# A change to a kernel

A Trainium2 kernel in raw Bass. Each change is traced through the code before it is run; then its result is given, and at the end why.

## The inputs

From the reference program:

~~~python
kernel_name = 'mk_vit_tower_postln_d1_tok_img256_r4_4946d8'
~~~

The reference program's inputs, by name, type and shape:

~~~text
x: float32 [32, 64, 64, 1]
L0_tok_p_w: float32 [3, 32]
L0_tok_p_b: float32 [32]
L0_tok_fw1: float32 [4, 32, 32, 12, 12, 2]
L0_tok_fw2: float32 [4, 32, 32, 12, 12, 2]
L0_tok_w_w: float32 [4, 32, 32]
L0_tok_w_b: float32 [4, 32]
L0_tok_bn_g: float32 [4, 32]
L0_tok_bn_b: float32 [4, 32]
L0_tok_q_w: float32 [32, 1]
L0_tok_q_b: float32 [1]
L0_attn_Wq: float32 [4, 64, 64]
L0_attn_Wk: float32 [4, 64, 64]
L0_attn_Wv: float32 [4, 64, 64]
L0_attn_Wo: float32 [4, 64, 64]
L0_attn_bo: float32 [4, 64]
L0_attn_ln1_g: float32 [4, 64]
L0_attn_ln1_b: float32 [4, 64]
L0_attn_W1: float32 [4, 64, 256]
L0_attn_b1: float32 [4, 256]
L0_attn_W2: float32 [4, 256, 64]
L0_attn_b2: float32 [4, 64]
L0_attn_ln2_g: float32 [4, 64]
L0_attn_ln2_b: float32 [4, 64]
L0_ffn_sW1: float32 [64, 64]
L0_ffn_sb1: float32 [64]
L0_ffn_sW2: float32 [64, 128]
L0_ffn_sb2: float32 [128]
L0_ffn_sW3: float32 [128, 64]
L0_ffn_sb3: float32 [64]
L0_ffn_eW1: float32 [4, 64, 128]
L0_ffn_eb1: float32 [4, 128]
L0_ffn_eW2: float32 [4, 128, 64]
L0_ffn_eb2: float32 [4, 64]
L0_ffn_eW3: float32 [4, 64, 64]
L0_ffn_eb3: float32 [4, 64]
L0_ffn_gW: float32 [64, 4]
L0_ffn_gb: float32 [4]
~~~

## The kernel

This version passes the check below. Parts that the changes do not touch are left out, as marked.

~~~python
import itertools
import numpy as np
import concourse.bass as bass
from concourse import mybir
from contextlib import ExitStack
LAYERS = 4
BATCH = 32
S = 64
CH = 32
MODES = 12
Q = 32
P = 128
# ... lines 13 to 61 left out
        for par in range(2):
# ... lines 63 to 91 left out
        both = np.einsum("jk,m->jkm", wave_x @ fx, wave_y @ fy)
# ... lines 93 to 108 left out
        pair, par = ky // 2, ky % 2
# ... lines 110 to 121 left out
        for part in range(4):
# ... lines 123 to 159 left out
def tower_kernel(nc, pixels, turned, weights, lift_rows, modes, table, grid, grid_spectra, tower_out):
# ... lines 161 to 166 left out
    KYP = MODES // 2
# ... lines 168 to 172 left out
    with ExitStack() as ctx:
        def sb(name, shape):
            return ctx.enter_context(nc.sbuf_tensor(name, shape, f32))
        def sem(name):
            return ctx.enter_context(nc.semaphore(name))
# ... lines 178 to 189 left out
        ps = ctx.enter_context(nc.psum_tensor("ps", [P, 4096], f32))
# ... lines 191 to 206 left out
        G = [A[:, 2048 * i:2048 * (i + 1)] for i in range(4)]
# ... lines 208 to 222 left out
        def bank(i, n=1):
            return ps[:, 512 * i:512 * (i + n)]
# ... lines 225 to 280 left out
        s_out = sem("s_out")
# ... lines 282 to 286 left out
        def _(sp):
# ... lines 288 to 317 left out
            sp.dma_start(kept_table, grid[:, GRID_ALL + L_TURNED:]).then_inc(s_out, 16)
            sp.wait_ge(s_out, 16)
# ... lines 320 to 322 left out
        def _(pool):
            def negate(l, ky):
                pool.wait_ge(s_rload[ky], 16 * (l + 1))
                nc.gpsimd.tensor_scalar(W[ky][:, :, 0:CH], W[ky][:, :, 0:CH], sign, 0.0, ALU.mult, ALU.add).then_inc(s_rky, 1)
# ... lines 327 to 331 left out
        def _(act):
            act.wait_ge(s_lift, 3)
            nc.scalar.copy(l_spec, bank(1)[:, 0:MODES * PAIRS]).then_inc(s_lspec, 1)
            scale, bias = small[:, 0:1], small[:, 1:2]
            for l in range(L):
                def relu(n):
                    pair = Vk[:, :, P * n:P * (n + 1)]
                    nc.scalar.activation(pair, pair, ACT.Relu, bias=bias, scale=scale).then_inc(s_relu, 1)
# ... lines 340 to 353 left out
                if l == L - 1:
# ... lines 355 to 369 left out
                    nc.scalar.activation(small[:, 10:11], small[:, 9:10], ACT.Sqrt).then_inc(s_sqrt, 1)
                    act.wait_ge(s_one, 1)
                    nc.scalar.copy(z_one[:, 0:384], bank(0)[:, 0:384]).then_inc(s_onea, 1)
                    act.wait_ge(s_oney, 1)
                    nc.scalar.copy(g_one[:, 0:512], bank(2)).then_inc(s_ga, 1)
                    act.wait_ge(s_pbias, 1)
                    act.wait_ge(s_u0, 1)
                    nc.scalar.activation(u_out[:, 0:512], bank(4), ACT.Identity, bias=small[:, 14:15], scale=1.0).then_inc(s_ua, 1)
                    break
                for q in range(OCT):
                    for r in range(4):
                        for h in range(2):
                            act.wait_ge(s_U, 2 * (UNITS * l + 4 * q + r) + h + 1)
                            nc.scalar.activation(Vm[:, 2 * h:2 * h + 2, r, 512 * q:512 * (q + 1)],
                                                 bank(half_of_u(q, r) + 2 * h, 2).rearrange("p (m n) -> p m n", m=2),
                                                 ACT.Identity, bias=w_bias[l]).then_inc(s_V, 1)
                act.wait_ge(s_bn, 3 * l + 3)
                nc.scalar.activation(small[:, 10:11], small[:, 9:10], ACT.Sqrt).then_inc(s_sqrt, 1)
        @block.vector
        def _(dve):
            chain = [0]
            def link(ins):
                chain[0] += 1
                ins.then_inc(s_chain, 1)
                dve.wait_ge(s_chain, chain[0])
            nc.vector.memset(ps[:, :], 0.0).then_inc(s_zero, 1)
# ... lines 396 to 408 left out
            def lifted(k):
# ... lines 410 to 412 left out
                for ky in range(2 * k, 2 * k + 2):
                    view = MZ[:, 512 * ky:512 * (ky + 1)].rearrange("p (i s) -> p i s", s=Q)
                    fixed = l_fixed[:, Q * ky:Q * (ky + 1)].unsqueeze(1).broadcast_to([P, PAIRS, Q])
                    nc.vector.scalar_tensor_tensor(out=view, in0=view, scalar=lift_col[:, 0:1], in1=fixed,
                                                   op0=ALU.mult, op1=ALU.add).then_inc(s_min, 1)
            for l in range(L):
# ... lines 419 to 450 left out
                if l == L - 1:
# ... lines 452 to 455 left out
                    for k in range(KYP):
# ... lines 457 to 467 left out
                        if k == 0:
# ... lines 469 to 473 left out
                            nc.vector.reduce_sum(tally[:, C_MEAN + 1:C_MEAN + 2], MZ[:, 0:32], mybir.AxisListType.X).then_inc(s_Z, 1)
# ... lines 475 to 480 left out
                    nc.vector.reduce_sum(small[:, 3:4], weighed[:, C_MEAN:C_ALL], mybir.AxisListType.X).then_inc(s_bn, 2)
# ... lines 482 to 490 left out
                    nc.vector.tensor_tensor(small[:, 15:16], small[:, 0:1], q_gain, ALU.mult).then_inc(s_p, 1)
                    dve.wait_ge(s_p, 1)
                    nc.vector.tensor_scalar(m_spectra, last_t[:, L_SPECTRA:L_SPECTRA + 48], small[:, 15:16], None,
                                            ALU.mult).then_inc(s_masks, 1)
                    dve.wait_ge(s_wp, 1)
                    link(nc.vector.tensor_copy(small[:, 17:18], bank(7)[:, 0:1]))
                    nc.vector.tensor_scalar(m_pixels, last_t[:, L_PIXELS:L_PIXELS + 256], small[:, 17:18], None,
                                            ALU.mult).then_inc(s_masks, 1)
                    link(nc.vector.tensor_tensor(small[:, 12:13], small[:, 0:1], small[:, 6:7], ALU.mult))
                    link(nc.vector.tensor_tensor(small[:, 12:13], bn_bias[l], small[:, 12:13], ALU.add))
                    nc.vector.tensor_tensor(small[:, 16:17], small[:, 12:13], q_gain, ALU.mult).then_inc(s_p, 1)
# ... lines 502 to 549 left out
                nc.vector.tensor_tensor(small[:, 4:5], small[:, 7:8], small[:, 7:8], ALU.mult).then_inc(s_bn, 1)
# ... lines 551 to 555 left out
                nc.vector.scalar_tensor_tensor(out=small[:, 1:2], in0=small[:, 0:1], scalar=small[:, 5:6], in1=bn_bias[l],
                                               op0=ALU.mult, op1=ALU.add).then_inc(s_norm, 1)
                dve.wait_ge(s_norm, l + 1)
        @block.tensor
        def _(pe):
            pe.wait_ge(s_zero, 1)
            pe.wait_ge(s_const, 96)
            nc.tensor.matmul(bank(2)[:, 0:P].rearrange("p (b c) -> p b c", b=4), lift,
                             conv_w[0].unsqueeze(1).broadcast_to([P, 4, CH]), start=True, stop=True).then_inc(s_lift, 1)
# ... lines 565 to 574 left out
            for l in range(L):
                layout = l % 2
                def forward_y(u):
# ... lines 578 to 580 left out
                    for yh in range(2):
                        for j in range(4):
                            for i in range(4):
                                rows = slice(Q * i, Q * (i + 1))
                                last = nc.tensor.matmul(bank(i)[Q * j:Q * (j + 1), :].rearrange("p (s k c) -> p s k c", s=2, k=8),
                                                        fwd_y[rows, Q * yh:Q * (yh + 1)],
                                                        T3[rows, j // 2, yh, slots, 8 * (j % 2):8 * (j % 2) + 8, :],
                                                        start=yh == 0, stop=yh == 1, tile_position=(Q * i, Q * j))
# ... lines 589 to 598 left out
                def convolve(m):
# ... lines 600 to 602 left out
                    for j in range(4):
                        for ii in range(2):
                            rows = slice(Q * (2 * (m % 2) + ii), Q * (2 * (m % 2) + ii + 1))
                            last = nc.tensor.matmul(bank(6 + ii)[Q * j:Q * (j + 1), :].rearrange("p (k n) -> p k n", k=4), conv_w[l][rows, :],
                                                    Vk[rows, 4 * j:4 * (j + 1), P * n:P * (n + 1)], start=True, stop=True,
                                                    tile_position=(rows.start, Q * j))
# ... lines 609 to 636 left out
                def grid_of(quad):
                    at = 512 * half_of_x(quad) + P * KYP
                    nc.tensor.matmul(ps[:, at:at + P], lift_w[0:64, :], grid_x[0:64, :], start=True, stop=True, tile_position=(0, 0))
                def inverse_x(quad, ks):
                    base = half_of_x(quad)
                    for k in ks:
                        for par in range(2):
                            rows = slice(64 * par, 64 * (par + 1))
                            at = 512 * (base + 2 * par) + P * k
                            last = nc.tensor.matmul(ps[:, at:at + P], MZ[rows, 1024 * k + P * quad:1024 * k + P * (quad + 1)],
                                                    inv_x[layout][rows, :], start=True, stop=True, tile_position=(64 * par, 0))
# ... lines 648 to 652 left out
                for k in range(KYP):
# ... lines 654 to 661 left out
                    for kx in range(MODES):
                        for par in range(2):
                            for kxh in range(2):
                                rows = slice(64 * kxh, 64 * (kxh + 1))
# ... lines 666 to 668 left out
                                last = nc.tensor.matmul(out.rearrange("p (i b) -> p i b", b=2),
                                                        W[ky][rows, kx, :], src, start=True, stop=True, tile_position=(64 * kxh, 64 * par))
# ... lines 671 to 673 left out
                    if l == L - 1:
# ... lines 675 to 677 left out
                        for par in range(2):
                            for kxh in range(2):
                                for ri in range(2):
                                    rows = slice(Q * (2 * kxh + ri), Q * (2 * kxh + ri + 1))
                                    at = Q * (2 * par + ri)
                                    ky = 2 * k + par
                                    src = MZ[rows, 512 * ky:512 * (ky + 1)].rearrange("p (i k b) -> p k i b", i=PAIRS, b=2)[:, 0:MODES]
                                    last = nc.tensor.matmul(bank(4 + kxh)[at:at + Q, 0:384].rearrange("p (k i b) -> p k i b", i=PAIRS, b=2),
                                                            conv_w[l][rows, :], src, start=True, stop=True, tile_position=(rows.start, at))
# ... lines 687 to 689 left out
                def unit(q, r):
                    base = half_of_u(q, r)
                    kernel, depth, back = (conv_w[l], Q, inv_y) if l else (lift_w[:, 0:CH], 1, grid_y)
                    def inverse_y(step):
                        for quad in range(2):
                            for h in range(2):
                                rows = slice(64 * h, 64 * (h + 1))
                                i = ((0, 2, 1, 3), (1, 3, 0, 2))[h][step]
                                x = Q * (16 * i + 4 * r)
                                at = 512 * (base + i) + 256 * quad + P * h
                                last = nc.tensor.matmul(ps[:, at:at + P], G[(2 * q + quad) % 4][rows, x:x + P], back[rows, :],
                                                        start=False, stop=step >= 2 and quad == 1, tile_position=(64 * h, 0))
                        return last
                    done = 2 * (UNITS * l + 4 * q + r)
                    for j in range(4):
                        for i in range(4):
                            rows = slice(Q * i, Q * i + depth)
                            nc.tensor.matmul(bank(base + i)[Q * j:Q * (j + 1), :], kernel[rows, :],
                                             Vm[rows, j, r, 512 * q:512 * (q + 1)], start=True, stop=False,
                                             tile_position=(Q * i, Q * j))
# ... lines 710 to 750 left out
            def warm(n):
                for _ in range(n):
                    nc.tensor.matmul(bank(7), first, tab[:, 0:512], start=True, stop=True)
            pe.wait_ge(s_square, 2 * PAIRS)
            warm(3)
            pe.wait_ge(s_bn, 3 * (L - 1) + 2)
            nc.tensor.matmul(bank(6)[:, 0:2], average, small[:, 2:4], start=True, stop=True).then_inc(s_join, 1)
            warm(3)
            pe.wait_ge(s_p, 1)
            nc.tensor.matmul(bank(7)[:, 0:1], last_t[0:Q, L_TURNED:], small[0:Q, 15:16], start=True, stop=True,
                             tile_position=(0, 0)).then_inc(s_wp, 1)
            pe.wait_ge(s_masks, 1)
            for k in range(KYP):
                for kxh in range(2):
                    at = Q * (k % 4)
                    last = nc.tensor.matmul(bank(kxh)[at:at + 8, 0:384], m_spectra[:, 8 * k:8 * (k + 1)],
                                            MZ[:, 1024 * k + 384 * kxh:1024 * k + 384 * (kxh + 1)],
                                            start=k < 4, stop=k >= 4 or k in (2, 3), tile_position=(0, at))
            last.then_inc(s_one, 1)
            def pixels_of(h, ks):
                for k in ks:
                    for b in range(2):
                        for kh in range(2):
                            at = 64 * b + Q * kh
                            nc.tensor.matmul(bank(4 + h)[at:at + Q, :], m_pixels[:, Q * k:Q * (k + 1)],
                                             Vk[:, 8 * kh + k, 512 * (2 * h + b):512 * (2 * h + b + 1)],
                                             start=k == 0, stop=False, tile_position=(0, at))
# ... lines 778 to 784 left out
            for h in range(2):
                for t in range(8):
                    for b in range(2):
                        for ri in range(2):
                            at = 64 * b + Q * ri
                            image = 16 * h + 8 * b + t
                            last = nc.tensor.matmul(bank(2 + h)[at:at + 2 * MODES, S * t:S * (t + 1)],
                                                    z_one[:, image:image + BATCH * (2 * MODES - 1) + 1:BATCH],
                                                    last_t[:, L_Y + S * ri:L_Y + S * (ri + 1)], start=True, stop=True, tile_position=(0, at))
# ... lines 794 to 802 left out
DEPTH = 4
EMB = 64
HEADS = 8
DH = EMB // HEADS
FF = 4 * EMB
TILES = BATCH * S // P
GROUPS = 4
GT = TILES // GROUPS
GP = GT // 2
GH = GT * HEADS
GW = GT * EMB
VW = P + 2
# ... lines 815 to 817 left out
NATURAL = 3 * P + 2 + EXPERTS
W_LN, W_B1, W_BO, W_LAYER = 896, 900, 902, 904
E_1, E_2, E_3, E_S1, E_S2, E_S3 = 0, 512, 768, 896, 1024, 1152
E_G, E_B1, E_B2, E_SB1, E_SB2, E_GB, E_B3, E_SB3, E_ALL = 1216, 1224, 1228, 1230, 1231, 1232, 1236, 1748, 1749
def token_layout(Wq, Wk, Wv, Wo, bo, ln1_g, ln1_b, W1, b1, W2, b2, ln2_g, ln2_b):
    out = np.zeros((DEPTH, P, W_LAYER), np.float32)
    for l in range(DEPTH):
        for par in range(2):
            rows = slice(EMB * par, EMB * (par + 1))
# ... lines 827 to 832 left out
            out[l, rows, W_BO] = bo[l]
            out[l, rows, W_BO + 1] = b2[l]
# ... lines 835 to 840 left out
def mixture_layout(sW1, sb1, sW2, sb2, sW3, sb3, eW1, eb1, eW2, eb2, eW3, eb3, gW, gb):
    out = np.zeros((P, E_ALL), np.float32)
    for par in range(2):
        rows = slice(EMB * par, EMB * (par + 1))
# ... lines 845 to 853 left out
            out[rows, E_B2 + ep] = eb2[2 * ep + par]
    for e in range(EXPERTS):
        out[:, E_2 + EMB * e:E_2 + EMB * (e + 1)] = eW2[e]
        out[:, E_B1 + e] = eb1[e]
        for t in range(TILES):
            at = E_B3 + EMB * (t % 8)
            out[EXPERTS * t + e, at:at + EMB] = eb3[e]
    out[:, E_S3:E_S3 + EMB] = sW3
    out[:, E_SB2] = sb2
# ... lines 863 to 869 stand in the diff
    for b, kh, i, k in itertools.product(range(2), range(2), range(4), range(8)):
        natural[b, kh, i, k, b, i, kh, k] = 1.0
    return np.concatenate([np.eye(P), own, np.eye(P) - np.kron(np.eye(2), np.full((EMB, EMB), 1.0 / EMB)), mean, prefer,
                           natural.reshape(P, P)], axis=1).astype(np.float32)
def token_kernel(nc, tower_out, layers, mixture, table, out):
    f32 = mybir.dt.float32
    ALU = mybir.AluOpType
    ACT = mybir.ActivationFunctionType
    X_AXIS = mybir.AxisListType.X
    SCALE = DH ** -0.25
    G = GROUPS
    NX = TILES * EMB
    with ExitStack() as ctx:
        def sb(name, shape):
            return ctx.enter_context(nc.sbuf_tensor(name, shape, f32))
        def sem(name):
            return ctx.enter_context(nc.semaphore(name))
        ctx.callback(shared.close)
        kept = rooms.pop()
        def in_room(i):
            return kept[:, KEPT_ALL + NX * i:KEPT_ALL + NX * (i + 1)]
        u0T = in_room(0)
        xT = in_room(1)
        sqT = in_room(2)
        h0T = in_room(3)
        hT = in_room(4)
        qs = in_room(5)
        qe = sb("qe", [P, NX])
        ks = sb("ks", [P, NX])
# ... lines 899 to 906 stand in the diff
        wsum = sb("wsum", [P, DEPTH, 4])
        bcol = sb("bcol", [P, 2 * DEPTH + 1])
        wm = sb("wm", [P, E_ALL])
        cst = sb("cst", [P, NATURAL])
        dev = sb("dev", [P, TILES])
        rdev = sb("rdev", [P, TILES])
        tiny = sb("tiny", [P, 2 + 4 * DEPTH + 3])
        st = sb("st", [P, 12, TILES])
        hst = sb("hst", [P, 4, TILES * HEADS])
        kst = sb("kst", [P, 4, TILES])
        gates = sb("gates", [P, 9, TILES * EXPERTS])
        ps = ctx.enter_context(nc.psum_tensor("tps", [P, 4096], f32))
        zT, zsq, nrm, coT, zb = qs, qe, ke, vs, ks
        ident, own, centre = (cst[:, P * i:P * (i + 1)] for i in range(3))
        mean, prefer = cst[:, 3 * P:3 * P + 2], cst[:, 3 * P + 2:3 * P + 2 + EXPERTS]
        u0, natural, first_centre = (kept[:, a:b] for a, b in ((KEPT_TOKENS, KEPT_TABLE), (KEPT_TABLE, KEPT_TABLE + P),
                                                               (KEPT_TABLE + P, KEPT_ALL)))
        def bank(g, i, at=0, n=GW):
            return ps[:, 512 * (2 * g + i) + at:512 * (2 * g + i) + at + n]
        def part(a, g, k=1):
            return a[:, k * GW * g:k * GW * (g + 1)]
        def stat(i, g):
            return st[:, i, GT * g:GT * (g + 1)]
# ... lines 930 to 937 left out
        s_bcol = sem("s_bcol")
        s_bc = sem("s_bc")
# ... lines 940 to 944 left out
        s_rb = sem("s_rb")
        s_tiny = sem("s_tiny")
        s_h0 = sem("s_h0")
        s_h = sem("s_h")
        s_kq = sem("s_kq")
        s_ks = sem("s_ks")
        s_qs = sem("s_qs")
        s_ke = sem("s_ke")
        s_qe = sem("s_qe")
# ... lines 954 to 963 stand in the diff
        s_oT = sem("s_oT")
        s_wo = sem("s_wo")
        s_x = sem("s_x")
        s_ff = sem("s_ff")
        s_gl = sem("s_gl")
        s_ff2 = sem("s_ff2")
        s_zsq = sem("s_zsq")
        s_zvar = sem("s_zvar")
        s_zdev = sem("s_zdev")
# ... lines 973 to 1002 left out
        h1 = sb("h1", [P, 18 * 512])
        h2 = sb("h2", [P, 12 * 512])
# ... lines 1005 to 1007 left out
        HALF = NX // 2
        def mbank(i, n=HALF):
            return ps[:, 512 * (i % 8):512 * (i % 8) + n]
# ... lines 1011 to 1025 left out
        def _(sp):
# ... lines 1027 to 1029 left out
            for h in range(2):
                sp.wait_ge(s_nrm, h + 1)
                for b in range(2):
                    rows, at = slice(S * b, S * (b + 1)), BATCH // 2 * h + 8 * b
                    sp.dma_start(out[at:at + 8].rearrange("t x y -> x t y"),
# ... lines 1035 to 1037 left out
        def _(pool):
            for l in range(DEPTH):
                for which in range(2):
                    pool.wait_ge(s_wl[l], 16)
                    for g in range(G):
                        pool.wait_ge(s_h0, (2 * l + which) * G + g + 1)
                        gain, bias = (wl[:, l, W_LN + 2 * which + i:W_LN + 2 * which + i + 1] for i in range(2))
                        nc.gpsimd.tensor_scalar(part(hT, g), part(h0T, g), gain, bias, ALU.mult, ALU.add).then_inc(s_h, 1)
            for g in range(G):
                pool.wait_ge(s_x, (2 * DEPTH - 2) * G + g + 1)
                nc.gpsimd.tensor_tensor(part(zb, g), part(xT, g), part(u0T, g), ALU.add).then_inc(s_zb, 1)
        @block.scalar
        def _(act):
            nc.scalar.dma_start(cst[:, :], table[:, 0:NATURAL]).then_inc(s_cst, 16)
            nc.scalar.dma_start(wl[:, 0, :], layers[0]).then_inc(s_wl[0], 16)
            for g in range(G):
                act.wait_ge(s_utr, g + 1)
                nc.scalar.copy(part(h0T, g), bank(g, 0)).then_inc(s_uraw, 1)
            act.wait_ge(s_tiny, 1)
            def deviation(n, ready, done):
                for g in range(G):
                    act.wait_ge(ready, n * G + g + 1)
                    nc.scalar.activation(dev[:, GT * g:GT * (g + 1)], bank(g, 0, 0, GT), ACT.Sqrt,
                                         bias=tiny[:, 0:1]).then_inc(done, 1)
            loads = [0]
            def preload(f):
                loads[0] += 1
                nc.scalar.activation(tiny[:, 1 + loads[0]:2 + loads[0]], tiny[:, 0:1], f)
            def square(l, which):
                for g in range(G):
                    n = 2 * l + which
                    if n:
                        act.wait_ge(s_x, (n - 1) * G + g + 1)
                    else:
                        act.wait_ge(s_u0T, g + 1)
                    nc.scalar.activation(part(sqT, g), part(xT if n else u0T, g), ACT.Square).then_inc(s_sq, 1)
            for l in range(DEPTH):
                preload(ACT.Sqrt)
# ... lines 1076 to 1096 stand in the diff
                for g in range(G):
                    act.wait_ge(s_ff, l * G + g + 1)
                    for c in range(2):
                        nc.scalar.activation(part(gl, g, 4)[:, 2 * GW * c:2 * GW * (c + 1)].rearrange("p (a n) -> p a n", a=2),
                                             bank(g, 0, 0, 1024).rearrange("p (a n) -> p a n", a=2)[:, :, GW * c:GW * (c + 1)],
                                             ACT.Gelu, bias=wl[:, l, W_B1 + c:W_B1 + c + 1]).then_inc(s_gl, 1)
            preload(ACT.Sqrt)
            for g in range(G):
                act.wait_ge(s_x, (2 * DEPTH - 1) * G + g + 1)
                nc.scalar.activation(part(sqT, g), part(xT, g), ACT.Square).then_inc(s_zsq, 1)
            deviation(0, s_zvar, s_zdev)
            preload(ACT.Exp)
# ... lines 1109 to 1120 left out
            nc.scalar.copy(coT[:, 0:P], mbank(MT, P)).then_inc(s_coT, 1)
# ... lines 1122 to 1126 left out
            preload(ACT.Sqrt)
# ... lines 1128 to 1130 left out
            for h in range(2):
                act.wait_ge(s_evar, h + 1)
                nc.scalar.activation(dev[:, 8 * h:8 * (h + 1)], mbank(MV + 3 * h, 8), ACT.Sqrt,
                                     bias=tiny[:, 0:1]).then_inc(s_edev, 1)
        @block.vector
        def _(dve):
            chain = [0]
            def link(ins):
                chain[0] += 1
                ins.then_inc(s_link, 1)
# ... lines 1141 to 1147 stand in the diff
            def centre_layer(l):
                dve.wait_ge(s_wl[l], 16)
                wo = wl[:, l, W_O:W_O + P].rearrange("p (a e) -> p a e", e=EMB)
                w2 = wl[:, l, W_2:W_2 + P].rearrange("p (a e) -> p a e", e=EMB)
                for i, w in enumerate((wo, w2)):
                    total = wsum[:, l, 2 * i:2 * i + 2]
                    link(nc.vector.reduce_sum(total, w, X_AXIS))
                    last = nc.vector.scalar_tensor_tensor(out=w, in0=total.unsqueeze(2).broadcast_to([P, 2, EMB]), scalar=-1.0 / EMB,
                                                          in1=w, op0=ALU.mult, op1=ALU.add)
                    last.then_inc(s_wcen, 1)
            def scaled(l, which):
                for g in range(G):
                    n = 2 * l + which
                    dve.wait_ge(s_ln, n * G + g + 1)
                    nc.vector.reciprocal(rdev[:, GT * g:GT * (g + 1)], dev[:, GT * g:GT * (g + 1)]).then_inc(s_r, 1)
                for g in range(G):
                    dve.wait_ge(s_rb, n * G + g + 1)
                    nc.vector.tensor_tensor(part(h0T, g), part(xT if n else u0T, g), bank(g, 0), ALU.mult).then_inc(s_h0, 1)
            def residual(l, which, done, b):
                for g in range(G):
# ... lines 1168 to 1171 left out
                    nc.vector.scalar_tensor_tensor(out=part(xT, g), in0=bank(g, b), scalar=bcol[:, 2 * l + which:2 * l + which + 1],
                                                   in1=part(zb if last_one else xT if l or which else u0T, g),
                                                   op0=ALU.add, op1=ALU.add).then_inc(s_x, 1)
            def centre_mixture():
                dve.wait_ge(s_wm, 16)
                third = [(wm[:, at:at + EMB * n].rearrange("p (n c) -> p n c", c=EMB), n) for at, n in ((E_3, 2), (E_S3, 1), (E_B3, 8))]
                for i, (w, n) in enumerate(third):
                    total = st[:, i, 0:n]
                    link(nc.vector.reduce_sum(total, w, X_AXIS))
                    nc.vector.scalar_tensor_tensor(out=w, in0=total.unsqueeze(2).broadcast_to([P, n, EMB]), scalar=-1.0 / EMB,
                                                   in1=w, op0=ALU.mult, op1=ALU.add).then_inc(s_scen, 1)
            for l in range(DEPTH):
# ... lines 1184 to 1191 stand in the diff
                    kmax = kst[:, 0, GT * g:GT * (g + n)].rearrange("p (g i) -> p g i", g=n)
                    hmax = hst[:, 0, GH * g:GH * (g + n)].rearrange("p (g h) -> p g h", g=n)
                    link(nc.vector.reduce_max(kmax, k4, X_AXIS))
                    nc.vector.tensor_tensor(ks[:, GW * g:GW * (g + n)].rearrange("p (g i n) -> p g i n", g=n, n=S), k4,
                                            kmax.unsqueeze(3).broadcast_to([P, n, GT, S]), ALU.subtract).then_inc(s_ks, n)
                    link(nc.vector.reduce_max(hmax, q4, X_AXIS))
                    nc.vector.tensor_tensor(qs[:, GW * g:GW * (g + n)].rearrange("p (g h d) -> p g h d", g=n, d=DH), q4,
                                            hmax.unsqueeze(3).broadcast_to([P, n, GH, DH]), ALU.subtract).then_inc(s_qs, n)
                for g in (0, 2):
# ... lines 1201 to 1227 stand in the diff
                if l + 1 < DEPTH:
                    centre_layer(l + 1)
                if l == 0:
                    centre_mixture()
                residual(l, 1, s_ff2, 0)
            for g in range(G):
                dve.wait_ge(s_zdev, g + 1)
                nc.vector.reciprocal(rdev[:, GT * g:GT * (g + 1)], dev[:, GT * g:GT * (g + 1)]).then_inc(s_zr, 1)
            for g in range(G):
                dve.wait_ge(s_zrb, g + 1)
                dve.wait_ge(s_x, (2 * DEPTH - 1) * G + g + 1)
                nc.vector.tensor_tensor(part(hT, g), part(xT, g), bank(g, 0), ALU.mult).then_inc(s_nT, 1)
# ... lines 1240 to 1244 left out
            def spread(i):
                return st[:, i, :].unsqueeze(2).broadcast_to(te)
            dve.wait_ge(s_sb3, 1)
            nc.vector.tensor_copy(bcol[:, 2 * DEPTH:2 * DEPTH + 1], mbank(5, 1)).then_inc(s_sb3, 1)
            link(nc.vector.tensor_tensor(gate(2), mbank(7, TILES * EXPERTS).rearrange("p (t e) -> p t e", e=EXPERTS),
                                         wm[:, E_GB:E_GB + EXPERTS].unsqueeze(1).broadcast_to(te), ALU.add))
            link(nc.vector.reduce_max(st[:, 9, :], gate(2), X_AXIS))
            nc.vector.tensor_tensor(gate(0), gate(2), spread(9), ALU.subtract).then_inc(s_glog, 1)
            dve.wait_ge(s_gexp, 1)
            link(nc.vector.reduce_sum(st[:, 9, :], gate(1), X_AXIS))
            link(nc.vector.reciprocal(st[:, 10, :], st[:, 9, :]))
            link(nc.vector.tensor_tensor(gate(2), gate(1), spread(10), ALU.mult))
            def pick_first(values, best, top, chosen):
                link(nc.vector.tensor_tensor(gate(4), gate(values), spread(best), ALU.is_ge))
                link(nc.vector.tensor_tensor(gate(4), gate(4), prefer.unsqueeze(1).broadcast_to(te), ALU.mult))
                link(nc.vector.reduce_max(st[:, top, :], gate(4), X_AXIS))
                link(nc.vector.tensor_tensor(gate(chosen), gate(4), spread(top), ALU.is_ge))
            link(nc.vector.reduce_max(st[:, 9, :], gate(2), X_AXIS))
            pick_first(2, 9, 11, 3)
            link(nc.vector.scalar_tensor_tensor(out=gates[:, 5, :], in0=gates[:, 3, :], scalar=-2.0, in1=gates[:, 2, :],
                                                op0=ALU.mult, op1=ALU.add))
            link(nc.vector.reduce_max(st[:, 10, :], gate(5), X_AXIS))
# ... lines 1267 to 1270 left out
            link(nc.vector.reciprocal(st[:, 10, :], st[:, 9, :]))
            link(nc.vector.tensor_tensor(gate(4), gate(6), spread(8), ALU.mult))
            link(nc.vector.tensor_tensor(gate(4), gate(4), gate(3), ALU.add))
            nc.vector.tensor_tensor(gate(7), gate(4), spread(10), ALU.mult)
            nc.vector.tensor_tensor(gate(8), gate(4), spread(10), ALU.mult).then_inc(s_coef, 1)
# ... lines 1276 to 1279 left out
            for half in range(2):
                for n in range(4):
# ... lines 1282 to 1285 left out
                    nc.vector.tensor_tensor(dst, dst, mbank(MC[4 * half + n]), ALU.mult).then_inc(s_hs, 1)
# ... lines 1287 to 1292 left out
            for h in range(2):
                dve.wait_ge(s_m3, h + 1)
                nc.vector.scalar_tensor_tensor(out=zT[:, HALF * h:HALF * (h + 1)], in0=mbank(M3 + h), scalar=bcol[:, 2 * DEPTH:2 * DEPTH + 1],
                                               in1=hT[:, HALF * h:HALF * (h + 1)], op0=ALU.add, op1=ALU.add).then_inc(s_zT, 1)
            for h in range(2):
                dve.wait_ge(s_edev, h + 1)
                link(nc.vector.reciprocal(rdev[:, 8 * h:8 * (h + 1)], dev[:, 8 * h:8 * (h + 1)]))
                dve.wait_ge(s_etr, h + 1)
                nc.vector.tensor_tensor(nrm[:, HALF * h:HALF * (h + 1)].rearrange("p (t e) -> p t e", e=EMB),
                                        mbank(MO + h).rearrange("p (t e) -> p t e", e=EMB),
                                        rdev[:, 8 * h:8 * (h + 1)].unsqueeze(2).broadcast_to([P, 8, EMB]), ALU.mult).then_inc(s_nrm, 1)
        @block.tensor
        def _(pe):
            for g in range(G):
                for t in range(GP):
                    last = nc.tensor.matmul(bank(g, 0, P * t, P), part(u0, g)[:, P * t:P * (t + 1)], natural, start=True, stop=True)
                last.then_inc(s_utr, 1)
            for g in range(G):
# ... lines 1311 to 1319 stand in the diff
                return last
            def spread_over_features(g):
                for t in range(GP):
                    for par in range(2):
                        r = rdev[:, GT * g + 2 * t + par:GT * g + 2 * t + par + 1].broadcast_to([P, EMB])
                        last = nc.tensor.matmul(bank(g, 0, P * t, P)[EMB * par:EMB * (par + 1), :], r, ident, start=True, stop=True)
                return last
            def variance(l, which):
                n = 2 * l + which
                for g in range(G):
                    pe.wait_ge(s_sq, n * G + g + 1)
                    token_variance(g).then_inc(s_var, 1)
                for g in range(G):
                    pe.wait_ge(s_r, n * G + g + 1)
                    spread_over_features(g).then_inc(s_rb, 1)
# ... lines 1335 to 1391 stand in the diff
                    pe.wait_ge(s_h, (2 * l + 1) * G + g + 1)
                    for c in range(2):
                        for par in range(2):
                            rows = slice(EMB * par, EMB * (par + 1))
                            last = nc.tensor.matmul(bank(g, par, GW * c), w[rows, W_1 + P * c:W_1 + P * (c + 1)],
                                                    part(hT, g)[rows, :], start=True, stop=True, tile_position=(EMB * par, 0))
                    last.then_inc(s_ff, 1)
                pe.wait_ge(s_wcen, 2 * l + 2)
                for g in range(G):
                    pe.wait_ge(s_gl, 2 * (l * G + g + 1))
                    for c in range(2):
                        for par in range(2):
                            last = nc.tensor.matmul(bank(g, 0)[EMB * par:EMB * (par + 1), :], w[:, W_2 + EMB * c:W_2 + EMB * (c + 1)],
                                                    part(gl, g, 4)[:, GW * (2 * c + par):GW * (2 * c + par + 1)],
# ... lines 1406 to 1414 left out
            nc.tensor.matmul(mbank(5, 1), centre, wm[:, E_SB3:E_SB3 + 1], start=True, stop=True).then_inc(s_sb3, 1)
# ... lines 1416 to 1421 left out
            def freed(at):
                was = at - 8
# ... lines 1424 to 1431 left out
            def first_layer(i):
# ... lines 1433 to 1437 left out
                if i < 16:
                    half, e, par = i // 8, (i // 2) % 4, i % 2
                    rows = slice(EMB * par, EMB * (par + 1))
                    last = nc.tensor.matmul(mbank(M1 + i), wm[rows, E_1 + HID * e:E_1 + HID * (e + 1)],
                                            hT[rows, HALF * half:HALF * (half + 1)], start=True, stop=True, tile_position=(EMB * par, 0))
# ... lines 1443 to 1457 left out
            nc.tensor.transpose(mbank(MT, P), gates[:, 7:9, :].rearrange("p a n -> p (a n)"), ident).then_inc(s_ctr, 1)
# ... lines 1459 to 1468 left out
            def shared_second(i):
                half, par = (i - 4) // 2, i % 2
                rows = slice(EMB * par, EMB * (par + 1))
                freed(M2[i])
                free_after(s_m1v, s_m1a, first_v, 17 + half)
                nc.tensor.matmul(mbank(M2[i]), wm[rows, E_S2:E_S2 + P], h1[rows, HALF * (16 + half):HALF * (17 + half)],
                                 start=True, stop=True, tile_position=(EMB * par, 0)).then_inc(s_m2, 1)
            def tile_of(half, par, n):
                return 8 * half + 2 * n + par
            def spread_gates(half):
                for ep in range(2):
                    for par in range(2):
                        freed(MC[4 * half + 2 * ep + par])
                    for n in range(4):
                        for par in range(2):
                            at = EMB * par + Q * half
                            rows = slice(at, at + Q)
                            for e2 in range(2):
                                one = EMB * par + EXPERTS * tile_of(half, par, n) + 2 * ep + e2
                                last = nc.tensor.matmul(mbank(MC[4 * half + 2 * ep + par])[EMB * e2:EMB * (e2 + 1), P * n:P * (n + 1)],
                                                        ident[rows, one:one + 1].broadcast_to([Q, EMB]), coT[rows, 0:P],
                                                        start=True, stop=True, tile_position=(at, EMB * e2))
# ... lines 1491 to 1502 left out
            for half in range(2):
# ... lines 1504 to 1506 left out
                for ep in range(2):
                    for par in range(2):
                        at = HALF * (8 * half + 2 * ep + par)
                        nc.tensor.matmul(dst[par], wm[:, E_3 + EMB * ep:E_3 + EMB * (ep + 1)], h2[:, at:at + HALF], start=ep == 0, stop=False)
                for par in range(2):
                    at = HALF * (4 + 2 * half + par)
                    nc.tensor.matmul(dst[par], wm[:, E_S3:E_S3 + EMB], h2[:, at:at + HALF], start=False, stop=False)
                rows = slice(Q * half, Q * (half + 1))
                for n in range(4):
                    for par in range(2):
                        at = E_B3 + EMB * (tile_of(half, par, n) % 8)
                        last = nc.tensor.matmul(dst[par][:, P * n:P * (n + 1)], wm[rows, at:at + EMB], coT[rows, 0:P],
                                                start=False, stop=n == 3, tile_position=(Q * half, EMB * par))
                last.then_inc(s_m3, 1)
            for h in range(2):
                pe.wait_ge(s_zT, h + 1)
                for t in range(4 * h, 4 * (h + 1)):
                    last = nc.tensor.transpose(mbank(MO + h)[:, P * (t % 4):P * (t % 4 + 1)], zT[:, P * t:P * (t + 1)], ident)
# ... lines 1525 to 1559 left out
~~~

## The check

Each version is built for the chip and then run in the instruction-level simulator with its race detector on. The run must end, and the outputs must be finite and agree with the reference within bounds. A version can fail by a data race, a semaphore race, a deadlock, NaN or inf, wrong values, a read of memory that it has not written, or a refusal by the build. The simulator fills memory that was never written with NaN and refuses most reads of bytes that still belong to an earlier tile. The race detector takes semaphore waits and drains, with what follows from them, as order. Queue order serves between TensorE's matmuls and transposes, except in the row-tile case below; on another engine it does not order a compute instruction's write after an earlier compute instruction's read, whatever the distance. It also counts as data races, when nothing orders them, two engines on one PSUM bank and 32-partition quadrant, reads included; two matmuls from different row tiles of one tiling mode into one bank and quadrant; and two Pool instructions in which different Q7 cores both read or both write the same 16 partitions, the cores being counted from each operand's start partition. A wait on an engine's compute instruction covers its earlier compute instructions. Most reads of SBUF or PSUM bytes last written under another tensor's name are refused, padding included.

## Change 1, to the kernel above

~~~diff
--- before.py
+++ after.py
@@ -863,7 +863,7 @@
     out[:, E_GB:E_GB + EXPERTS] = gb
     return out
 def token_constants():
-    own = np.kron(np.eye(2 * HEADS), np.ones((DH, DH)))
+    own = np.tile(np.kron(np.eye(HEADS), np.ones((DH, DH))), (2, 2))
     mean = np.kron(np.eye(2), np.full((EMB, 1), 1.0 / EMB))
     prefer = np.tile(np.arange(EXPERTS, 0.0, -1.0), (P, 1))
     natural = np.zeros((2, 2, 4, 8, 2, 4, 2, 8))
@@ -899,8 +899,8 @@
         ke = sb("ke", [P, NX])
         kqT = sb("kqT", [P, GROUPS, 2, GW])
         vs = sb("vs", [P, TILES // 2 * VW])
-        vt = vs[:, :].rearrange("p (n e) -> p n e", e=VW)
-        cx = sb("cx", [P, 2 * NX])
+        vt = vs[:, :].rearrange("p (n a e) -> p n a e", a=2, e=EMB + 1)
+        cx = sb("cx", [P, NX])
         oT = sb("oT", [P, NX])
         gl = sb("gl", [P, 4 * NX])
         wl = sb("wl", [P, DEPTH, W_LAYER])
@@ -954,10 +954,14 @@
         s_v = sem("s_v")
         s_vs = sem("s_vs")
         s_ones = sem("s_ones")
+        s_hsum = sem("s_hsum")
         s_qn = sem("s_qn")
         s_ktr = sem("s_ktr")
         s_qtr = sem("s_qtr")
-        s_kqT = sem("s_kqT")
+        s_kT = sem("s_kT")
+        s_qT = sem("s_qT")
+        s_krec = sem("s_krec")
+        s_oTv = sem("s_oTv")
         s_ctx = sem("s_ctx")
         s_cx = sem("s_cx")
         s_out = sem("s_attn")
@@ -1076,21 +1080,43 @@
                 square(l, 0)
                 deviation(2 * l, s_var, s_ln)
                 preload(ACT.Exp)
-                for g in range(G):
+                def k_exponential(g):
                     act.wait_ge(s_ks, l * G + g + 1)
                     nc.scalar.activation(part(ke, g), part(ks, g), ACT.Exp, scale=SCALE).then_inc(s_ke, 1)
+                def q_exponential(g):
                     act.wait_ge(s_qs, l * G + g + 1)
                     nc.scalar.activation(part(qe, g), part(qs, g), ACT.Exp, scale=SCALE).then_inc(s_qe, 1)
+                def v_copy(g):
                     act.wait_ge(s_v, l * G + g + 1)
-                    nc.scalar.copy(vt[:, GP * g:GP * (g + 1), 0:P], bank(g, 1).rearrange("p (t e) -> p t e", e=P)).then_inc(s_vs, 1)
-                for g in range(G):
+                    nc.scalar.copy(vt[:, GP * g:GP * (g + 1), :, 0:EMB],
+                                   bank(g, 1).rearrange("p (t a e) -> p t a e", t=GP, a=2)).then_inc(s_vs, 1)
+                def k_copy(g):
                     act.wait_ge(s_ktr, l * G + g + 1)
+                    nc.scalar.copy(kqT[:, g, 0, :], bank(g, 1, GW)).then_inc(s_kT, 1)
+                for g in range(2):
+                    k_exponential(g)
+                    q_exponential(g)
+                    v_copy(g)
+                for g in range(2, G):
+                    v_copy(g)
+                for g in range(2):
+                    k_copy(g)
+                for g in range(2, G):
+                    k_exponential(g)
+                for g in range(2, G):
+                    q_exponential(g)
+                    k_copy(g)
+                preload(ACT.Sqrt)
+                for g in range(G):
+                    act.wait_ge(s_krec, 2 * l + g // 2 + 1)
                     act.wait_ge(s_qtr, l * G + g + 1)
-                    nc.scalar.copy(kqT[:, g].rearrange("p a n -> p (a n)"), bank(g, 0, 0, 2 * GW)).then_inc(s_kqT, 1)
-                preload(ACT.Sqrt)
+                    for i in range(GT):
+                        last = nc.scalar.activation(kqT[:, g, 1, S * i:S * (i + 1)], bank(g, 0, GW + S * i, S), ACT.Identity,
+                                                    scale=kst[:, 2, GT * g + i:GT * g + i + 1])
+                    last.then_inc(s_qT, 1)
                 for g in range(G):
                     act.wait_ge(s_out, l * G + g + 1)
-                    nc.scalar.copy(part(oT, g), bank(g, 0)).then_inc(s_oT, 1)
+                    nc.scalar.copy(part(oT, g)[0:EMB, :], bank(g, 0)[0:EMB, :]).then_inc(s_oT, 1)
                 square(l, 1)
                 deviation(2 * l + 1, s_var, s_ln)
                 preload(ACT.Gelu)
@@ -1141,7 +1167,7 @@
                 dve.wait_ge(s_link, chain[0])
             dve.wait_ge(s_cst, 16)
             nc.vector.memset(tiny[:, 0:1], EPS).then_inc(s_tiny, 1)
-            nc.vector.memset(vt[:, :, P:VW], 1.0).then_inc(s_ones, 1)
+            nc.vector.memset(vt[:, :, :, EMB:EMB + 1], 1.0).then_inc(s_ones, 1)
             for g in range(G):
                 dve.wait_ge(s_ucen, g + 1)
                 nc.vector.tensor_copy(part(u0T, g), bank(g, 1)).then_inc(s_u0T, 1)
@@ -1184,8 +1210,12 @@
                 scaled(l, 0)
                 if l == 0:
                     centre_layer(0)
+                dve.wait_ge(s_bcol, l + 1)
+                nc.vector.tensor_copy(bcol[:, 2 * l:2 * l + 2], bank(3, 1, GW, 2)).then_inc(s_bc, 1)
                 for g, n in ((0, 1), (1, 1), (2, 2)):
                     dve.wait_ge(s_kq, l * G + g + n)
+                    if n == 2:
+                        dve.wait_ge(s_vs, l * G + g + 1)
                     both = ps[:, 1024 * g:1024 * (g + n)].rearrange("p (g n) -> p g n", g=n)
                     k4 = both[:, :, 0:GW].rearrange("p g (i n) -> p g i n", n=S)
                     q4 = both[:, :, GW:2 * GW].rearrange("p g (h d) -> p g h d", d=DH)
@@ -1201,27 +1231,27 @@
                     dve.wait_ge(s_qe, l * G + g + 2)
                     q3 = qe[:, GW * g:GW * (g + 2)].rearrange("p (h d) -> p h d", d=DH)
                     hsum, hrec = hst[:, 1, GH * g:GH * (g + 2)], hst[:, 2, GH * g:GH * (g + 2)]
-                    link(nc.vector.reduce_sum(hsum, q3, X_AXIS))
+                    nc.vector.reduce_sum(hsum, q3, X_AXIS).then_inc(s_hsum, 1)
+                    for of in range(g, g + 2):
+                        dve.wait_ge(s_ctx, l * G + of + 1)
+                    sums = ps[:, 1024 * g:1024 * (g + 2)].rearrange("p (g b n) -> p g b n", g=2, b=2)[:, :, :, EMB:EMB + EMB + 2:EMB + 1]
+                    krec = kst[:, 2, GT * g:GT * (g + 2)].rearrange("p (g t b) -> p g b t", g=2, b=2)
+                    nc.vector.reciprocal(krec, sums).then_inc(s_krec, 1)
+                    dve.wait_ge(s_hsum, 2 * l + g // 2 + 1)
                     link(nc.vector.reciprocal(hrec, hsum))
                     nc.vector.tensor_tensor(qs[:, GW * g:GW * (g + 2)].rearrange("p (h d) -> p h d", d=DH), q3,
                                             hrec.unsqueeze(2).broadcast_to([P, 2 * GH, DH]), ALU.mult).then_inc(s_qn, 2)
-                def context(g, b, t):
-                    return bank(g, b, VW * t, P)
-                for first_g, n in ((0, 1), (1, 3)):
-                    for g in range(first_g, first_g + n):
-                        dve.wait_ge(s_ctx, l * G + g + 1)
-                    sums = ps[:, 1024 * first_g:1024 * (first_g + n)].rearrange("p (g b n) -> p g b n", g=n, b=2)[:, :, :, P:P + VW + 1:VW]
-                    krec = kst[:, 2, GT * first_g:GT * (first_g + n)].rearrange("p (g t b) -> p g b t", g=n, b=2)
-                    link(nc.vector.reciprocal(krec, sums))
-                    for g in range(first_g, first_g + n):
-                        for t in range(GP):
-                            for b in range(2):
-                                i = GT * g + 2 * t + b
-                                last = nc.vector.scalar_tensor_tensor(out=cx[:, P * i:P * (i + 1)], in0=context(g, b, t),
-                                                                      scalar=kst[:, 2, i:i + 1], in1=own, op0=ALU.mult, op1=ALU.mult)
-                        last.then_inc(s_cx, 1)
-                dve.wait_ge(s_bcol, l + 1)
-                nc.vector.tensor_copy(bcol[:, 2 * l:2 * l + 2], bank(3, 1, 0, 2)).then_inc(s_bc, 1)
+                for g in range(G):
+                    dve.wait_ge(s_qtr, l * G + g + 1)
+                    dve.wait_ge(s_ctx, l * G + g + 1)
+                    context = ps[:, 1024 * g:1024 * (g + 1)].rearrange("p (b n) -> p b n", b=2)[:, :, 0:VW]
+                    nc.vector.tensor_tensor(part(cx, g).rearrange("p (t b n) -> p b t n", b=2, n=EMB),
+                                            context.rearrange("p b (t n) -> p b t n", t=GP)[:, :, :, 0:EMB],
+                                            own[:, 0:EMB].unsqueeze(1).unsqueeze(1).broadcast_to([P, 2, GP, EMB]),
+                                            ALU.mult).then_inc(s_cx, 1)
+                for g in range(G):
+                    dve.wait_ge(s_out, l * G + g + 1)
+                    nc.vector.tensor_copy(part(oT, g)[EMB:P, :], bank(g, 1)[EMB:P, :]).then_inc(s_oTv, 1)
                 dve.wait_ge(s_bc, l + 1)
                 residual(l, 0, s_wo, 1)
                 scaled(l, 1)
@@ -1311,9 +1341,9 @@
                 pe.wait_ge(s_uraw, g + 1)
                 nc.tensor.matmul(bank(g, 1), first_centre, part(h0T, g), start=True, stop=True).then_inc(s_ucen, 1)
             pe.wait_ge(s_cst, 16)
-            def warm(n):
+            def warm(n, g, i, at):
                 for _ in range(n):
-                    nc.tensor.matmul(bank(0, 1, GW), centre, cst[:, 0:GW], start=True, stop=True)
+                    nc.tensor.matmul(bank(g, i, at), centre, cst[:, 0:GW], start=True, stop=True)
             def token_variance(g):
                 for t in range(GP):
                     last = nc.tensor.matmul(bank(g, 0, 2 * t, 2), part(sqT, g)[:, P * t:P * (t + 1)], mean, start=True, stop=True)
@@ -1335,57 +1365,64 @@
             for l in range(DEPTH):
                 w = wl[:, l, :]
                 if l:
-                    warm(2)
+                    warm(2, 0, 1, GW)
                 variance(l, 0)
                 pe.wait_ge(s_wl[l], 16)
+                nc.tensor.matmul(bank(3, 1, GW, 2), centre, w[:, W_BO:W_BO + 2], start=True, stop=True).then_inc(s_bcol, 1)
                 for g in range(G):
                     pe.wait_ge(s_h, 2 * l * G + g + 1)
                     h = part(hT, g)
                     nc.tensor.matmul(bank(g, 0), w[:, W_K:W_K + P], h, start=True, stop=True)
+                    if g == G - 1:
+                        pe.wait_ge(s_bc, l + 1)
                     for i, done in enumerate((s_kq, s_v)):
                         for t in range(GP):
                             last = nc.tensor.matmul(bank(g, i, GW * (1 - i))[:, P * t:P * (t + 1)], h[:, P * t:P * (t + 1)],
                                                     w[:, W_QV + P * i:W_QV + P * (i + 1)], start=True, stop=True)
                         last.then_inc(done, 1)
-                pe.wait_ge(s_vs, l * G + 1)
-                for g in range(G):
-                    pe.wait_ge(s_ke, l * G + g + 1)
-                    pe.wait_ge(s_qs, l * G + g + 1)
-                    for t in range(GP):
-                        last = nc.tensor.transpose(bank(g, 0, P * t, P), part(ke, g)[:, P * t:P * (t + 1)], ident)
-                    last.then_inc(s_ktr, 1)
-                    if g % 2:
-                        warm(3 if g == 1 else 2)
+                pe.wait_ge(s_ones, 1)
+                for first_g in (0, 2):
+                    pe.wait_ge(s_qs, l * G + first_g + 2)
+                    for g in range(first_g, first_g + 2):
+                        pe.wait_ge(s_vs, l * G + g + 1)
+                        pe.wait_ge(s_ke, l * G + g + 1)
+                        for t in range(GP):
+                            last = nc.tensor.transpose(bank(g, 1, GW + P * t, P), part(ke, g)[:, P * t:P * (t + 1)], ident)
+                        last.then_inc(s_ktr, 1)
+                    warm(2, first_g, 0, 0)
+                    for g in range(first_g, first_g + 2):
+                        pe.wait_ge(s_kT, l * G + g + 1)
+                        for t in range(GP):
+                            for b in range(2):
+                                for par in range(2):
+                                    rows = slice(S * b, S * (b + 1))
+                                    at = P * t + EMB * par
+                                    last = nc.tensor.matmul(bank(g, b, (EMB + 1) * t, EMB + 1)[EMB * par:EMB * (par + 1), :],
+                                                            kqT[rows, g, 0, at:at + EMB], vt[rows, GP * g + t, par, :],
+                                                            start=True, stop=True, tile_position=(S * b, EMB * par))
+                        last.then_inc(s_ctx, 1)
                 for g in range(G):
                     pe.wait_ge(s_qn, l * G + g + 1)
                     for t in range(GP):
                         last = nc.tensor.transpose(bank(g, 0, GW + P * t, P), part(qs, g)[:, P * t:P * (t + 1)], ident)
                     last.then_inc(s_qtr, 1)
                     if g == 1:
-                        warm(4)
-                pe.wait_ge(s_ones, 1)
-                for g in range(G):
-                    pe.wait_ge(s_kqT, l * G + g + 1)
-                    pe.wait_ge(s_vs, l * G + g + 1)
-                    for t in range(GP):
-                        for b in range(2):
-                            rows = slice(S * b, S * (b + 1))
-                            last = nc.tensor.matmul(bank(g, b, VW * t, VW), kqT[rows, g, 0, P * t:P * (t + 1)],
-                                                    vt[rows, GP * g + t, :], start=True, stop=True,
-                                                    tile_position=(S * b, 0))
-                    last.then_inc(s_ctx, 1)
+                        pe.wait_ge(s_krec, 2 * l + 2)
+                        warm(2, 3, 1, GW)
                 for g in range(G):
                     pe.wait_ge(s_cx, l * G + g + 1)
+                    pe.wait_ge(s_qT, l * G + g + 1)
                     for i in range(GT):
-                        last = nc.tensor.matmul(bank(g, 0, S * i, S), part(cx, g, 2)[:, P * i:P * (i + 1)],
-                                                kqT[:, g, 1, S * i:S * (i + 1)], start=True, stop=True)
+                        for par in range(2):
+                            rows = slice(EMB * par, EMB * (par + 1))
+                            last = nc.tensor.matmul(bank(g, par, S * i, S)[rows, :], part(cx, g)[rows, EMB * i:EMB * (i + 1)],
+                                                    kqT[rows, g, 1, S * i:S * (i + 1)], start=True, stop=True,
+                                                    tile_position=(EMB * par, EMB * par))
                     last.then_inc(s_out, 1)
-                nc.tensor.matmul(bank(3, 1, 0, 2), centre, w[:, W_BO:W_BO + 2], start=True, stop=True).then_inc(s_bcol, 1)
                 pe.wait_ge(s_wcen, 2 * l + 1)
                 for g in range(G):
                     pe.wait_ge(s_oT, l * G + g + 1)
-                    if g == G - 1:
-                        pe.wait_ge(s_bc, l + 1)
+                    pe.wait_ge(s_oTv, l * G + g + 1)
                     nc.tensor.matmul(bank(g, 1), w[:, W_O:W_O + P], part(oT, g), start=True, stop=True).then_inc(s_wo, 1)
                 variance(l, 1)
                 for g in range(G):
~~~

### Trace

1. The hunks in order.
- `own`: tiled 8-head block pattern, still 128×128.
- `vt` becomes [P, 8, 2, 65] (8·130 = 1040); `cx` shrinks to NX = 1024.
- New semaphores `s_hsum`, `s_kT`, `s_qT`, `s_krec`, `s_oTv`; `s_kqT` goes.
- ScalarE: exps and copies reordered; `k_copy` reads `bank(g, 1, GW)`; scaled q copy from `bank(g, 0, GW…)`; the `oT` copy takes partitions 0:64 only.
- VectorE: ones at column 64 of each half; `bcol` copy moved up, from `bank(3, 1, GW, 2)`; `s_vs` wait; `krec` inside the `hsum` loop; new `cx` product; `oT[64:128]` copy from `bank(g, 1)`.
- TensorE: `warm` takes a target; `bcol` matmul moved; k transposes into bank 2g+1; context and output matmuls in 64×64 tiles.
Constants: G=4, GT=4, GP=2, GW=256, VW=130; `bank(g, i)` is bank 2g+i.

2. The `bcol` matmul into bank 7, columns 256:258. TensorE issues it after `variance(l, 0)`, which waited `s_r` up to g=3. VectorE's last bank 7 access, `residual(l-1, 1, …, 0)` aside (bank 6), is `residual(l-1, 0, s_wo, 1)`, earlier than that reciprocal, so it is covered. The `scaled` products running meanwhile read banks 0, 2, 4, 6. The v matmul of g=3 into bank 7 follows `pe.wait_ge(s_bc, l + 1)`. Counts: `s_bcol` and `s_bc` rise by one a layer. Ordered.

3. The `n == 2` read, `both = ps[:, 2048:4096]`, columns 0:256 and 256:512 of each 1024 block. These are banks 4 and 6 only; `v_copy` reads banks 5 and 7. The wait `s_vs >= l*G+3` adds order and cannot block: `v_copy(2)` needs only `s_v`, plus the exps of g=0, 1, whose `s_ks`, `s_qs` come from earlier VectorE trips.

4. k transposes into bank 2g+1, columns 256:512. `pe.wait_ge(s_vs, l*G+g+1)` covers `v_copy(g)` on that bank. `warm(2, first_g, 0, 0)` writes bank 0 or 4 after `s_qs >= l*G+first_g+2` (2, then 4, in layer 0), which covers the VectorE reads of k4 and q4. Context matmuls wait `s_kT` for g, so `k_copy` has left bank 2g+1; bank 2g was released by the same `s_qs` wait.

5. Row tiles in the context matmuls. `tile_position=(S*b, EMB*par)` writes `bank(g, b, …)`, so row tile b has its own bank; par picks output partitions 0:64 or 64:128. Width 65, columns 0:65 and 65:130. Each matmul is start and stop alone, so cleared bits lose nothing. `rhs` `vt[rows, n, par, :]` holds 64 copied columns and the memset one, behind `s_ones` and `s_vs`. The preceding transposes and `warm` are untiled, a different tiling mode from these.

6. Deadlock trace, layer 0. VectorE g=0 waits `s_qe >= 2`, then `s_ctx` 1 and 2. TensorE needs `s_kT` 1, 2; ScalarE reaches `k_copy(0)` after `v_copy(3)`, needing `s_v >= 4`, which needs `s_h` and `s_bc`, both from earlier VectorE work. `s_ktr` 1, 2 need `s_ke` 2 and `s_vs` 2, already given. For first_g=2: ScalarE runs k exps 2, 3, q exp 2, `k_copy(2)` (waits `s_ktr >= 3`), q exp 3, `k_copy(3)` (`s_ktr >= 4`, needing `s_ke` 4 and `s_vs` 4). All reachable. VectorE g=2 gets `s_qe` 4, `s_ctx` 4, raises `s_krec` to 2 and `s_qn` to 4. TensorE's `s_krec >= 2l+2` after the g=1 transposes is met without TensorE. `s_qtr` 3, 4, `s_cx`, `s_qT`, `s_out` then follow. No cycle.

7. `krec` and the q transposes into bank 2g, columns 256:512. `sums` reads columns 64 and 129 of banks 2g..2g+3; `s_qn` is raised by a later VectorE instruction, so the transposes follow the read. `hsum` to `hrec` is ordered by `s_hsum >= 2l + g//2 + 1`. `warm(2, 3, 1, GW)` writes bank 7 after `s_krec` 2l+2, and `k_copy(3)` is covered through `s_kT`. The `cx` read of bank 7 waits `s_qtr >= l*G+4`, raised after that warm. The Trainium skill, "TensorE: Matmul & The Clock Gate", states that matmuls complete in program order, so this closes. The write of `kst[:, 2]` in layer l+1 follows ScalarE's reads in layer l through `s_qe`.

8. After `s_qtr` for g: who touches bank 2g? ScalarE, g=0, layer 0: `act.wait_ge(s_krec, 1)`, `act.wait_ge(s_qtr, 1)`, then four activations reading `bank(0, 0, 256 + 64*i, 64)`, all 128 partitions of bank 0. VectorE, g=0: `dve.wait_ge(s_qtr, 1)`, `dve.wait_ge(s_ctx, 1)`, then a `tensor_tensor` on `context = ps[:, 0:1024]` as b=2, columns 0:130: bank 0 columns 0:130 and bank 1 columns 0:130, all partitions.

9. Is there an order between those two reads? ScalarE's waits in this block are `s_krec` (raised by the reciprocals, earlier than the `cx` product) and `s_qtr` (TensorE). For g=0 the transpose waited only `s_qn >= 1`, also earlier than the product. So ScalarE does not follow the product. VectorE's waits before the product are `s_qtr`, `s_ctx`, `s_qe`, `s_hsum`; the latest ScalarE instruction they reach is `k_copy(3)` through `s_kT` and `s_ctx` 4, which precedes the scaled copies. `s_qT` is waited on only by TensorE, before the output matmuls. `s_cx` likewise only by TensorE. The removed code kept them apart: `s_kqT` preceded the context matmuls, and so the VectorE reads; that wait is gone. The Trainium skill, "PSUM — Partial Sum Buffer", states that a ScalarE read and a VectorE read on one bank and quadrant collide even at disjoint columns, and the check counts reads. Unordered reads of bank 0 by two engines, repeated on banks 2, 4, 6 in every layer.

10. The remaining places. Output matmuls: row tile par writes bank 2g+par, rows 64·par onward, after `s_cx` and `s_qT`. ScalarE copies bank 2g partitions 0:64, VectorE bank 2g+1 partitions 64:128: separate banks, disjoint `oT` partitions. The W_O matmul into bank 2g+1 waits both `s_oT` and `s_oTv`. Operands: `cx` product has one PSUM input and four dims; the scale pointer lies in SBUF. `krec` index i = 2t+b matches the `cx` layout `(t b n)` and the q columns 64·i. `own[:, 0:64]` gives both partition halves the head mask. Scaling q by the per-partition `krec` equals scaling the context rows, since both share the contraction partition. SBUF shrinks.

11. Weighing. Waits, counts, layouts and row tiles close; no deadlock or value fault shows in the printed lines. The one fault is step 9: no semaphore links the ScalarE q copy with the VectorE `cx` product on bank 2g, on any schedule, first in layer 0 at g=0. The forecast is a data race reported as a PSUM bank conflict.

Verdict before the run: it fails with a data race (chance of passing: 6 in 100).

### Result

The version failed with a data race.

~~~text
PsumBankConflict: PSUM bank conflict (core 0): DVE READ(tps) and the earlier Activation READ(tps) both use PSUM bank 0, partitions 0-31, and nothing orders them: the earlier instruction is Activation instruction #227 and engine DVE is only synchronized with Activation instructions through #222.
Prior Instruction I-6415 : ACT Activation out=[dt.float32@kqT_set+448:[[2048, 128], [1, 64]]] in=[dt.float32@tps_set+448:[[4096, 128], [1, 64]], 0, dt.float32@kst_set+35:[[64, 128], [1, 1]], 0] func=ActivationFunctionType.Identity  update:S[s_qT]++1
Current Instruction I-6967 : DVE TensorTensor wait:S[s_ctx]>=1 out=[dt.float32@cx_set:[[1024, 128], [64, 2], [128, 2], [1, 64]]] in=[dt.float32@tps_set:[[4096, 128], [512, 2], [65, 2], [1, 64]], dt.float32@cst_set+128:[[390, 128], [0, 2], [0, 2], [1, 64]]] op=AluOpType.mult  update:S[s_cx]++1
~~~

## Trying a fix

Step 9 found this fault. Activation #227 is the scaled q copy `scale=kst[:, 2, ...]` at `tps_set+448`, and the DVE TensorTensor updating `s_cx` reads bank 0 while synchronized only through #222. The product must wait for that group's `s_qT`; the copies never need `s_cx`, so this direction closes no cycle.

~~~diff
--- before.py
+++ after.py
@@ -1245,4 +1245,5 @@
                     dve.wait_ge(s_qtr, l * G + g + 1)
                     dve.wait_ge(s_ctx, l * G + g + 1)
+                    dve.wait_ge(s_qT, l * G + g + 1)
                     context = ps[:, 1024 * g:1024 * (g + 1)].rearrange("p (b n) -> p b n", b=2)[:, :, 0:VW]
                     nc.vector.tensor_tensor(part(cx, g).rearrange("p (t b n) -> p b t n", b=2, n=EMB),
~~~

`s_qT` rises once a group on the last of four copies, so `l * G + g + 1` covers every ScalarE read of bank 2g before the product, in all layers. Those copies need `s_krec` and `s_qtr`, both raised without any `s_cx` of the layer, so no deadlock should arise. Later copies touch other groups' banks. The remaining risk is a second fault in the changed attention block that the first report hid; the printed lines show none. Chance of passing: 87 in 100.

The patched version passed the check.

The run confirms that the patch cures the fault: no race is reported in any group or layer; the patched version was not run on a chip. It gives up the overlap of each product with its group's scaled copies. The first try's "the copies never need `s_cx`" holds within one layer only: later layers' copies follow it through the output matmuls. By the printed lines, having each group's copies wait for that group's `s_cx` instead would also order the two reads, since the product waits on none of those copies; that version was not run.

## Why change 1 failed

The rule is in the check's terms and agrees with the Trainium skill, "PSUM — Partial Sum Buffer": two engines on one bank and quadrant collide, reads and disjoint columns included. That page reports status 1004 and wrong read data, so a chip would be harmed when the reads overlap. Before the change, TensorE's `pe.wait_ge(s_kqT, ...)` stood ahead of the context matmuls, so `s_ctx` carried ScalarE's read to VectorE.

The trace in hindsight. The forecast before the failing run was right. Steps 8 and 9 decided it. The conflicts on banks 2, 4, 6 were not reported, the run having stopped first; the patched version's wait stands in the loop over all four groups.

Step 6 is loose in two places, and its conclusion stands. It counts `s_h` as VectorE work, but Pool raises it, after VectorE's `s_h0`. It says that `s_krec >= 2l+2` "is met without TensorE", but the second reciprocal waits `s_ctx` up to l*G+4, which TensorE raises earlier in its own queue.

The trace named no second fault, and the run of the patched version showed none. Steps 2 to 7 and 10 cover lines that the patched version keeps, so the check accepts them together.

To carry over. When a change moves a PSUM access, or a wait that ordered one, look for a chain of order between it and every access by another engine to the same bank and quadrant, reads included. Here one TensorE semaphore released both readers, which orders neither before the other. Disjoint columns do not separate a ScalarE read from a VectorE read; a different bank or quadrant, one engine for both reads, or order made by waits does.
